# A change to a kernel

A Trainium2 kernel in Tile. Each change is traced through the code before it is run; then its result is given, and at the end why.

## The inputs

From the reference program:

~~~python
kernel_name = 'mk_adaln_ffn_d2_seqx_r2_0e5e32'
~~~

The reference program's inputs, by name, type and shape:

~~~text
x: float32 [32, 128, 1024]
itok_B_1_198: int32 [32]
itok_B_0_6: int32 [32]
L0_cond_weights: float32 [200, 128, 128]
L0_ffn_gate_w: float32 [64, 1024]
L0_ffn_wg: float32 [64, 1024, 384]
L0_ffn_wu: float32 [64, 1024, 384]
L0_ffn_wd: float32 [64, 384, 1024]
L1_cond_W: float32 [1024, 1024]
L1_cond_A: float32 [8, 16, 1024]
L1_cond_Bm: float32 [8, 1024, 16]
L1_cond_scalings: float32 [8]
L1_ffn_base_w: float32 [1024, 1024]
L1_ffn_base_b: float32 [1024]
L1_ffn_router_w: float32 [8, 1024]
L1_ffn_router_b: float32 [8]
L1_ffn_lora_A: float32 [8, 1024, 16]
L1_ffn_lora_B: float32 [8, 16, 1024]
~~~

## The kernel

This version passes the check below. Parts that the changes do not touch are left out, as marked.

~~~python
from contextlib import ExitStack
import concourse.bass as bass
import concourse.tile as tile
from concourse import mybir
from concourse.masks import make_identity
from concourse._compat import with_exitstack
F32 = mybir.dt.float32
I32 = mybir.dt.int32
U32 = mybir.dt.uint32
AF = mybir.ActivationFunctionType
ALU = mybir.AluOpType
AX = mybir.AxisListType
PSUM = bass.MemoryType.PSUM
DRAM = bass.MemoryType.DRAM
P = 128
NB = 32
NT = NB * P
H = 1024
HC = H // P
E = 64
K = 8
I = 384
IC = I // P
CAP = 256
NJ = CAP // P
LOW = -3.0e38
LORA_SCALING = 2.0
E2 = 8
R = 16
GB = 4
NX = E2 * R + E2
NO = H + NX
BLOCKS = [(0, 388), (388, 776), (776, NO)]
PIECES = [(0, 126), (126, 320), (320, 512)]
BW = 388
NS = BLOCKS[1][1]
NA = NX + R
HH = HC // 2
KC = HC + 2
NQP = NB // 2
Q = 32
NQ = P // Q
W4 = H // NQ
@with_exitstack
def kernel_body(
    ctx: ExitStack,
    tc: tile.TileContext,
    x: bass.AP,
    cond: bass.AP,
    adapter: bass.AP,
    cond_w: bass.AP,
    x_t: bass.AP,
    gate_w: bass.AP,
    wg: bass.AP,
    wu: bass.AP,
    wd: bass.AP,
    WB: bass.AP,
    AT: bass.AP,
    scal: bass.AP,
    head_w: bass.AP,
    base_b: bass.AP,
    router_b: bass.AP,
    lora_B: bass.AP,
    out: bass.AP,
):
    nc = tc.nc
    dram = ctx.enter_context(tc.tile_pool(name="dram", bufs=1, space=DRAM))
    const = ctx.enter_context(tc.tile_pool(name="const", bufs=1))
    comb = ctx.enter_context(tc.tile_pool(name="comb", bufs=1))
    hbuf = dram.tile([NT + P, H], F32, name="hbuf")
    ybuf = dram.tile([NT + P, H], F32, name="ybuf")
    ranks = dram.tile([E, NB + 1, 2, P], F32, name="ranks")
    cwbuf = dram.tile([P, HC, NS], F32, name="cwbuf")
    ident = const.tile([P, P], F32, name="ident")
    make_identity(nc, ident)
    ones = const.tile([P, P], F32, name="ones")
    nc.gpsimd.memset(ones, 1.0)
    tri = const.tile([P, P], F32, name="tri")
    nc.gpsimd.affine_select(
        tri, ones, pattern=[[1, P]], compare_op=ALU.is_ge, fill=0.0, base=0, channel_multiplier=-1
    )
    pcol = const.tile([P, 1], F32, name="pcol")
    nc.gpsimd.iota(
        pcol, pattern=[[0, 1]], base=0, channel_multiplier=1, allow_small_or_imprecise_dtypes=True
    )
    iota_t = const.tile([P, P], F32, name="iota_t")
    nc.gpsimd.iota(
        iota_t, pattern=[[1, P]], base=0, channel_multiplier=0, allow_small_or_imprecise_dtypes=True
    )
    row0 = const.tile([P, E], F32, name="row0")
    nc.gpsimd.iota(
        row0,
        pattern=[[NB + 1, E]],
        base=0,
        channel_multiplier=0,
        allow_small_or_imprecise_dtypes=True,
    )
    slotc = const.tile([P, NJ], F32, name="slotc")
    nc.gpsimd.iota(
        slotc,
        pattern=[[P, NJ]],
        base=0,
        channel_multiplier=1,
        allow_small_or_imprecise_dtypes=True,
    )
    quad = const.tile([P, 1], F32, name="quad")
    over = const.tile([P, NQ - 1], F32, name="over")
    for q in range(1, NQ):
        nc.vector.tensor_scalar(over[:, q - 1 : q], pcol, float(q * Q), None, ALU.is_ge)
    nc.vector.tensor_reduce(quad, over, AX.X, ALU.add)
    inquad = const.tile([P, 1], F32, name="inquad")
    nc.vector.tensor_scalar(inquad, quad, -float(Q), pcol, ALU.mult, ALU.add)
    qmask = const.tile([P, NQ], F32, name="qmask")
    nc.vector.tensor_scalar(qmask, iota_t[:, 0:NQ], quad, None, ALU.is_equal)
    spread = const.tile([P, P], F32, name="spread")
    nc.gpsimd.iota(
        spread,
        pattern=[[0, NQ], [1, Q]],
        base=0,
        channel_multiplier=0,
        allow_small_or_imprecise_dtypes=True,
    )
    nc.vector.tensor_scalar(spread, spread, inquad, None, ALU.is_equal)
    cond_i = const.tile([P, NB], I32, name="cond_i")
    nc.sync.dma_start(cond_i, cond.to_broadcast([P, NB]))
    cond_rows = const.tile([P, NB], I32, name="cond_rows")
    nc.vector.tensor_scalar(cond_rows, cond_i, float(P), pcol, ALU.mult, ALU.add)
    adapter_i = const.tile([P, NB], I32, name="adapter_i")
    scal_bc = const.tile([P, E2], F32, name="scal_bc")
    adapter_rows = const.tile([P, NB], I32, name="adapter_rows")
    adapter_f = const.tile([P, NB], F32, name="adapter_f")
    smask = const.tile([P, NB, E2], F32, name="smask")
    own = const.tile([P, HC], F32, name="own")
    far = const.tile([P, 1], F32, name="far")
    rb_bc = const.tile([P, E2], F32, name="rb_bc")
    G_sb = comb.tile([P, NO], F32, name="G_sb")
    wpool = ctx.enter_context(ExitStack())
    wts = wpool.enter_context(tc.tile_pool(name="wts", bufs=2, side="right"))
    fpool = ctx.enter_context(ExitStack())
    fs = fpool.enter_context(tc.tile_pool(name="fs", bufs=1))
    pf = fpool.enter_context(tc.tile_pool(name="pf", bufs=1, space=PSUM))
    slot_tok = fs.tile([P, E * NJ], I32, name="slot_tok")
    slot_w = fs.tile([P, E * NJ], F32, name="slot_w")
    slot_row = fs.tile([P, E * NJ * NQ], I32, name="slot_row")
    upto = fs.tile([P, E, NB], F32, name="upto")
    def head_block(n):
        lo, hi = BLOCKS[n]
        hw = wts.tile([P, HC * BW], F32, name=f"hw_{n}", tag="wg")
        hw = hw[:, 0 : HC * (hi - lo)].rearrange("p (j o) -> p j o", j=HC)
        sync.dma_start(hw, head_w[:, lo:hi].rearrange("(j p) o -> p j o", p=P))
        return hw
    def left_block(u, k, tag):
        wb = wts.tile([P, 3, HC, P], F32, name=f"WB_{u}_{k}", tag=tag)
        sync.dma_start(wb, WB[:, 3 * k : 3 * k + 3, :, :])
        return [wb[:, d, :, :] for d in range(3)]
    def multiplied(n, d, hw, left, pool, tag, pe):
        w = BLOCKS[n][1] - BLOCKS[n][0]
        pcw = pool.tile([P, 512], F32, name=f"pcw_{n}_{d}", tag=tag)[:, 0:w]
        for j in range(HC):
            if j == HC // 2:
                yield
            pe.matmul(pcw, left[d][:, j, :], hw[:, j, :], start=(j == 0), stop=(j == HC - 1))
        yield pcw
    def kept(ins):
        tc.keep_in_program_order(ins)
        return ins
    class InOrder:
        def __init__(self, engine):
            self.engine = engine
        def __getattr__(self, name):
            op = getattr(self.engine, name)
            return lambda *args, **kw: kept(op(*args, **kw))
# ... lines 173 to 175 left out
    def looked_up(es):
        n = len(es)
        u = es[0]
        some = upto[:, u : u + n, :]
        batch = fs.tile([P, n, NJ], F32, name=f"batch_{u}", tag="batch", bufs=3)
        rank = fs.tile([P, n, NJ], F32, name=f"rank_{u}", tag="rank", bufs=3)
        for j in range(NJ):
            past = fs.tile([P, n, NB], F32, name=f"past_{u}_{j}", tag="past")
            dve.tensor_scalar(past, some, slotc[:, j : j + 1], None, ALU.is_le)
            dve.tensor_reduce(batch[:, :, j], past, AX.X, ALU.add)
            dve.tensor_tensor(past, past, some, ALU.mult)
            dve.tensor_reduce(rank[:, :, j], past, AX.X, ALU.max)
            dve.tensor_scalar(
                rank[:, :, j], rank[:, :, j], -1.0, slotc[:, j : j + 1], ALU.mult, ALU.add
            )
        row = fs.tile([P, n, NJ], I32, name=f"row_{u}", tag="row", bufs=3)
        dve.tensor_tensor(
            row, batch, row0[:, u : u + n].unsqueeze(2).to_broadcast([P, n, NJ]), ALU.add
        )
        return {"u": u, "n": n, "batch": batch, "rank": rank, "row": row, "rk": None, "got": 0}
    def fetched(some, count):
        if some["rk"] is None:
            some["rk"] = fs.tile(
                [P, some["n"] * NJ, 2, P], F32, name=f"rkg_{some['u']}", tag="rkg", bufs=2
            )
        for s in range(some["got"], some["got"] + count):
            kept(
                nc.gpsimd.indirect_dma_start(
                    out=some["rk"][:, s, :, :].rearrange("p i t -> p (i t)"),
                    out_offset=None,
                    in_=ranks.rearrange("e b i t -> (e b) (i t)"),
                    in_offset=bass.IndirectOffsetOnAxis(
                        ap=some["row"][:, s // NJ, s % NJ : s % NJ + 1], axis=0
                    ),
                )
            )
        some["got"] += count
    def found(some, lo, hi):
        u = some["u"] + lo
        n = (hi - lo) * NJ
        flat = some["batch"][:, lo:hi, :].rearrange("p e j -> p (e j)")
        rank = some["rank"][:, lo:hi, :].rearrange("p e j -> p (e j)")
        rk = some["rk"][:, lo * NJ : hi * NJ, :, :]
        hit = fs.tile([P, n, P], F32, name=f"hit_{u}", tag="hit")
        place = fs.tile([P, n], F32, name=f"place_{u}", tag="place")
        dve.tensor_tensor(
            hit, rk[:, :, 0, :], rank.unsqueeze(2).to_broadcast([P, n, P]), ALU.is_le
        )
        dve.tensor_reduce(place, hit, AX.X, ALU.add)
        dve.tensor_tensor(
            hit,
            iota_t.unsqueeze(1).to_broadcast([P, n, P]),
            place.unsqueeze(2).to_broadcast([P, n, P]),
            ALU.is_equal,
        )
        dve.tensor_tensor(hit, hit, rk[:, :, 1, :], ALU.mult)
        mine = slice(u * NJ, u * NJ + n)
        dve.tensor_reduce(slot_w[:, mine], hit, AX.X, ALU.add)
        empty = fs.tile([P, n], F32, name=f"empty_{u}", tag="empty")
        dve.tensor_scalar(empty, flat, float(NB), pcol, ALU.is_equal, ALU.mult)
        dve.tensor_tensor(place, place, empty, ALU.add)
        tok = fs.tile([P, n], F32, name=f"tok_{u}", tag="tok")
        dve.scalar_tensor_tensor(tok, flat, float(P), place, ALU.mult, ALU.add)
        byq = fs.tile([P, n, NQ], F32, name=f"byq_{u}", tag="byq")
        dve.tensor_tensor(
            byq,
            tok.unsqueeze(2).to_broadcast([P, n, NQ]),
            qmask.unsqueeze(1).to_broadcast([P, n, NQ]),
            ALU.mult,
        )
        dve.tensor_copy(slot_tok[:, mine], tok)
        prow = pf.tile([P, 512], F32, name=f"prow_{u}", tag="prow")[:, 0 : n * NQ]
        pe.matmul(
            prow, spread, byq.rearrange("p s q -> p (s q)"), start=True, stop=True
        )
        some["prow"] = (slice(u * NJ * NQ, (u * NJ + n) * NQ), prow)
    def placed(some):
        rows, prow = some["prow"]
        dve.tensor_scalar(slot_row[:, rows], prow, float(NQ), quad, ALU.mult, ALU.add)
    quarters = hbuf.rearrange("n (a w) -> (n a) w", a=NQ)
    def gathered(e):
        halves = []
        for j in range(NJ):
            xin = fs.tile([P, NQ, W4], F32, name=f"xin_{e}_{j}", tag="xin", bufs=4)
            for q in range(NQ):
                s = (e * NJ + j) * NQ + q
                kept(
                    nc.gpsimd.indirect_dma_start(
                        out=xin[:, q, :],
                        out_offset=None,
                        in_=quarters,
                        in_offset=bass.IndirectOffsetOnAxis(
                            ap=slot_row[:, s : s + 1], axis=0
                        ),
                    )
                )
            halves.append(xin)
        return halves
    with (
        tc.tile_pool(name="a1", bufs=1) as a1,
        tc.tile_pool(name="a6", bufs=6) as a6,
        tc.tile_pool(name="a2", bufs=2) as a2,
        tc.tile_pool(name="pa_big", bufs=4, space=PSUM) as pa_big,
        tc.tile_pool(name="pa_sm", bufs=3, space=PSUM) as pa_sm,
    ):
        xs, xTs, ws = {}, {}, {}
        def loaded_turned(b):
            xTs[b] = a6.tile([P, HC, P], F32, name=f"xTb_{b}", tag="xTb", bufs=4)
            sync.dma_start(xTs[b].rearrange("p j c -> p (j c)"), x_t[b])
        def loaded_batch(b):
            ws[b] = a6.tile([P, P], F32, name=f"w_{b}", tag="w_b")
            pool.indirect_dma_start(
                out=ws[b],
                out_offset=None,
                in_=cond_w,
                in_offset=bass.IndirectOffsetOnAxis(ap=cond_rows[:, b : b + 1], axis=0),
            )
            xs[b] = a6.tile([P, H], F32, name=f"x_{b}", tag="x_t")
            sync.dma_start(xs[b], x[b])
        def scored(g):
            pxg = pa_sm.tile([P, GB, E], F32, name=f"pxg_{g}", tag="sm")
            for t in range(GB):
                xT_b = xTs.pop(g * GB + t)
                for j in range(HC):
                    pe.matmul(
                        pxg[:, t, :],
                        xT_b[:, j, :],
                        gw_sb[:, j, :],
                        start=(j == 0),
                        stop=(j == HC - 1),
                    )
            xg = a2.tile([P, GB, E], F32, name=f"xg_{g}", tag="xg")
            dve.tensor_copy(xg, pxg)
            for b in range((g + 1) * GB, min((g + 2) * GB, NB)):
                loaded_turned(b)
            return xg
        def mixed(b):
            rows = slice(b * P, (b + 1) * P)
            h_sb = a2.tile([P, H], F32, name=f"h_{b}", tag="h_sb", bufs=3)
            for n in range(2):
                cols = slice(n * 512, (n + 1) * 512)
                ph = pa_big.tile([P, 512], F32, name=f"ph_{b}_{n}", tag="big")
                pe.matmul(ph, ws[b], xs[b][:, cols], start=True, stop=True)
                if n == 0:
                    act.copy(h_sb[:, cols], ph)
                else:
                    dve.tensor_copy(h_sb[:, cols], ph)
            act.dma_start(hbuf[rows, :], h_sb)
        def carried(b):
            sync.dma_start(ybuf[b * P : (b + 1) * P, :], x[b])
        def logits(g, xg):
            plog = pa_sm.tile([P, GB, E], F32, name=f"plog_{g}", tag="sm")
            for t in range(GB):
                pe.matmul(plog[:, t, :], ws[g * GB + t], xg[:, t, :], start=True, stop=True)
            top = a2.tile([P, GB, K], F32, name=f"top_{g}", tag="top")
            left = a2.tile([P, GB, E], F32, name=f"left_{g}", tag="left")
            for t in range(GB):
                dve.max(top[:, t, :], plog[:, t, :])
                dve.match_replace(left[:, t, :], top[:, t, :], plog[:, t, :], LOW)
            nmax = a2.tile([P, GB], F32, name=f"nmax_{g}", tag="nmax")
            dve.tensor_scalar(nmax, top[:, :, 0], -1.0, None, ALU.mult)
            ex = a2.tile([P, GB, E], F32, name=f"ex_{g}", tag="ex")
            for t in range(GB):
                act.activation(ex[:, t, :], plog[:, t, :], AF.Exp, bias=nmax[:, t : t + 1])
            mask = a2.tile([P, GB, E], F32, name=f"mask_{g}", tag="mask")
            dve.tensor_scalar(mask, left, LOW, None, ALU.is_equal)
            return ex, mask
        def weights_of(g, ex, mask):
            wt = a2.tile([P, GB, E], F32, name=f"wt_{g}", tag="wt")
            dve.tensor_tensor(wt, ex, mask, ALU.mult)
            wsum = a2.tile([P, GB], F32, name=f"wsum_{g}", tag="wsum")
            dve.tensor_reduce(wsum, wt, AX.X, ALU.add)
            rsum = a2.tile([P, GB], F32, name=f"rsum_{g}", tag="rsum")
            dve.reciprocal(rsum, wsum)
            dve.tensor_tensor(wt, wt, rsum.unsqueeze(2).to_broadcast([P, GB, E]), ALU.mult)
            return wt
        def counted(g, mask, wt):
            rk_sb = a2.tile([E, GB, 2, P], F32, name=f"rk_{g}", tag="rk", bufs=1)
            for i in range(2):
                prk = pa_sm.tile([E, 2, 2, P], F32, name=f"prk_{g}_{i}", tag="sm")
                for t in range(2):
                    pe.matmul(prk[:, t, 0, :], mask[:, 2 * i + t, :], tri, start=True, stop=True)
                    pe.matmul(prk[:, t, 1, :], wt[:, 2 * i + t, :], ident, start=True, stop=True)
                act.copy(rk_sb[:, 2 * i : 2 * i + 2, :, :], prk)
            act.dma_start(ranks[:, g * GB : (g + 1) * GB, :, :], rk_sb)
            pcnt = pa_sm.tile([P, GB, E], F32, name=f"pcnt_{g}", tag="sm")
            pe.matmul(pcnt, ones, mask, start=True, stop=True)
            for t in range(GB):
                b = g * GB + t
                if b == 0:
                    dve.tensor_copy(upto[:, :, b], pcnt[:, t, :])
                else:
                    dve.tensor_tensor(upto[:, :, b], upto[:, :, b - 1], pcnt[:, t, :], ALU.add)
        def combined(n, d):
            lo, hi = BLOCKS[n]
            halves = multiplied(n, d, hws[n], lefts, pa_big, "big", pe)
            next(halves)
            yield
            pcw = next(halves)
            if d < HC:
                cw = fs.tile([P, BW], F32, name=f"cw_{n}_{d}", tag="cw", bufs=3)[:, 0 : hi - lo]
                act.copy(cw, pcw)
                act.dma_start(cwbuf[:, d, lo:hi], cw)
            else:
                act.copy(G_sb[:, lo:hi], pcw)
            yield
        gw_sb = a1.tile([P, HC, E], F32, name="gw_sb")
        loaded_turned(0)
        sync.dma_start(gw_sb.rearrange("p j e -> p (j e)"), gate_w)
        for b in range(1, GB):
            loaded_turned(b)
        for b in range(6):
            loaded_batch(b)
        zeros = a1.tile([P, 256], F32, name="zeros")
        dve.memset(zeros, 0.0)
        pad = a1.tile([E, 2, P], F32, name="pad")
        dve.memset(pad[:, 0, :], float(NT))
        dve.memset(pad[:, 1, :], 0.0)
        NG = NB // GB
        rest = [(0, d) for d in range(HC + 1)]
        xg = scored(0)
        hws = {0: head_block(0)}
        lefts = left_block("a", 0, "wd")
        for g in range(NG):
            ex, mask = logits(g, xg)
            for t in range(GB):
                b = g * GB + t
                mixed(b)
                if t == 1:
                    wt = weights_of(g, ex, mask)
                if b + 6 < NB:
                    loaded_batch(b + 6)
                if b >= 8:
                    carried(b - 8)
            if g == NG - 2:
                for buf in (hbuf, ybuf):
                    act.dma_start(
                        buf[NT : NT + P, :].rearrange("p (n c) -> p n c", c=256),
                        zeros.unsqueeze(1).to_broadcast([P, H // 256, 256]),
                    )
                act.dma_start(ranks[:, NB, :, :], pad)
            for _ in range((0, 1, 1, 1, 1, 1, 2, 2)[g]):
                for _ in combined(*rest.pop(0)):
                    pass
            if g + 1 < NG:
                xg = scored(g + 1)
                if g == 0:
                    lefts += left_block("a", 1, "wd")
                    lefts += left_block("a", 2, "wu")
                if g == 4:
                    hws[1] = head_block(1)
            counted(g, mask, wt)
        part = {0: looked_up([0, 1, 2, 3])}
        fetched(part[0], 4 * NJ)
        for b in range(NB - 8, NB):
            carried(b)
        gathers = {}
        for d in range(HC + 1):
            step = combined(1, d)
            next(step)
            if d == 2:
                found(part[0], 0, 1)
                placed(part[0])
                gathers[0] = gathered(0)
            elif d == 3:
                found(part[0], 1, 2)
                placed(part[0])
                gathers[1] = gathered(1)
            elif d == 4:
                found(part[0], 2, 4)
                part[1] = looked_up([4, 5, 6, 7])
                fetched(part[1], 4 * NJ)
            next(step)
    nc.sync.dma_start(adapter_i, adapter.to_broadcast([P, NB]))
    nc.sync.dma_start(scal_bc, scal.to_broadcast([P, E2]))
    dve.tensor_scalar(adapter_rows, adapter_i, float(P), pcol, ALU.mult, ALU.add)
    dve.tensor_copy(adapter_f, adapter_i)
    dve.tensor_tensor(
        smask,
        adapter_f.unsqueeze(2).to_broadcast([P, NB, E2]),
        iota_t[:, 0:E2].unsqueeze(1).to_broadcast([P, NB, E2]),
        ALU.is_equal,
    )
    dve.tensor_tensor(
        smask, smask, scal_bc.unsqueeze(1).to_broadcast([P, NB, E2]), ALU.mult
    )
    dve.tensor_scalar(own, iota_t[:, 0:HC], float(Q), inquad, ALU.mult, ALU.add)
    dve.tensor_scalar(far, quad, float(W4), None, ALU.mult)
    dve.tensor_scalar(own, own, far, None, ALU.add)
    nc.sync.dma_start(rb_bc, router_b.to_broadcast([P, E2]))
    with (
        tc.tile_pool(name="b1", bufs=1, reuse_waits="tile") as b1,
        tc.tile_pool(name="b2", bufs=2, reuse_waits="tile") as b2,
        tc.tile_pool(name="b3", bufs=3, reuse_waits="tile") as b3,
        tc.tile_pool(name="pb_s", bufs=4, space=PSUM, reuse_waits="tile") as pb_s,
        tc.tile_pool(name="pb_o", bufs=2, space=PSUM, reuse_waits="tile") as pb_o,
    ):
        def columns(e, halves):
            xT = b2.tile([P, HC, CAP], F32, name=f"xT_{e}", tag="xT")
            for j in range(NJ):
                dve.transpose(
                    xT[:, :, j * P : (j + 1) * P].rearrange("p j (q r) -> p q j r", r=Q),
                    halves[j].rearrange("p q (j c) -> p q j c", c=Q),
                )
            return xT
        def loaded(e):
            wg_sb = wts.tile([P, HC * BW], F32, name=f"wg_{e}", tag="wg")
            nc.sync.dma_start(wg_sb[:, 0 : HC * I], wg[e])
            wg_sb = wg_sb[:, 0 : HC * I].rearrange("p (j i) -> p j i", j=HC)
            wu_sb = wts.tile([P, HC, I], F32, name=f"wu_{e}", tag="wu")
            nc.sync.dma_start(wu_sb.rearrange("p j i -> p (j i)"), wu[e])
            wd_sb = wts.tile([P, IC, H], F32, name=f"wd_{e}", tag="wd")
            nc.sync.dma_start(wd_sb.rearrange("p i h -> p (i h)"), wd[e])
            return wg_sb, wu_sb, wd_sb
        def weight_sums(e, wg_sb, wu_sb, right):
            b11, b21 = wg_sb[:, 0:HH, :], wg_sb[:, HH:HC, :]
            b12, b22 = wu_sb[:, 0:HH, :], wu_sb[:, HH:HC, :]
            t1, t2, t4 = (
                b1.tile([P, HH, I], F32, name=f"t{k}_{e}", tag=f"t{k}") for k in (1, 2, 4)
            )
            right.update({1: b11, 2: b21, 3: b22, 4: t4, 5: t1, 6: t2, 7: b12})
            yield dve.tensor_tensor(t1, b12, b11, ALU.subtract)
            yield dve.tensor_tensor(b12, b22, b12, ALU.subtract)
            yield dve.tensor_tensor(t2, b22, t1, ALU.subtract)
            yield dve.tensor_tensor(t4, b21, t2, ALU.subtract)
        def token_sums(e, xT, left):
            a11, a12 = xT[:, 0:HH, 0:P], xT[:, HH:HC, 0:P]
            a21, a22 = xT[:, 0:HH, P:CAP], xT[:, HH:HC, P:CAP]
            s1, s2, s4 = (
                b1.tile([P, HH, P], F32, name=f"s{k}_{e}", tag=f"s{k}") for k in (1, 2, 4)
            )
            left.update({1: a11, 2: a12, 3: s4, 4: a22, 5: s1, 6: s2, 7: a21})
            yield dve.tensor_tensor(s1, a21, a22, ALU.add)
            yield dve.tensor_tensor(a21, a11, a21, ALU.subtract)
            yield dve.tensor_tensor(s2, s1, a11, ALU.subtract)
            yield dve.tensor_tensor(s4, a12, s2, ALU.subtract)
        def product(e, k, left, right):
            bank = pb_s.tile([P, 512], F32, name=f"pp_{e}_{k}", tag="pp")[:, 0:I]
            for j in range(HH):
                nc.tensor.matmul(
                    bank, left[k][:, j, :], right[k][:, j, :], start=(j == 0), stop=(j == HH - 1)
                )
            return bank
        def added(e, name, one, other):
            out = b1.tile([P, I], F32, name=f"{name}_{e}", tag=name)
            dve.tensor_tensor(out, one, other, ALU.add)
            return out
        def first_product(e, left, right):
            p1 = b1.tile([P, I], F32, name=f"p1_{e}", tag="p1", bufs=2)
            nc.scalar.copy(p1, product(e, 1, left, right))
            return p1
        def sigmoid(e, name, gate):
            h = b1.tile([P, I], F32, name=f"{name}_{e}", tag=name)
            nc.scalar.activation(h, gate, AF.Sigmoid)
            return h
        def gated(e, p1, left, right, tokens, weights):
            u2 = added(e, "u2", p1, product(e, 6, left, right))
            p5 = product(e, 5, left, right)
# ... lines 534 to 556 left out
        def turned(e, j, h):
            pt = pb_o.tile([P, 4, P], F32, name=f"pth_{e}_{j}", tag="pth", bufs=1)
            for i in range(IC):
                nc.tensor.transpose(pt[:, i, :], h[:, i * P : (i + 1) * P], ident)
            hT = b2.tile([P, IC, P], F32, name=f"hTb_{e}_{j}", tag="hTb")
            nc.scalar.copy(hT, pt[:, 0:IC, :])
            return hT
        fetch, find, place, look = {}, {0: 1}, {1: 1}, {}
# ... lines 565 to 571 left out
        left, right = {}, {}
        for _ in weight_sums(0, *mine[:2], right):
            pass
        xT = columns(0, gathers[0])
        for _ in token_sums(0, xT, left):
# ... lines 577 to 579 left out
        for e in range(E):
# ... lines 581 to 597 left out
            for j in range(NJ):
                s = e * NJ + j
                o_sb = b3.tile([P, H], F32, name=f"o_{e}_{j}", tag="o_sb")
                for n in range(2):
                    cols = slice(n * 512, (n + 1) * 512)
                    po = pb_o.tile([P, 512], F32, name=f"po_{e}_{j}_{n}", tag="po")
# ... lines 604 to 631 left out
    c1 = ctx.enter_context(tc.tile_pool(name="c1", bufs=1, reuse_waits="tile"))
    c2 = ctx.enter_context(tc.tile_pool(name="c2", bufs=2, reuse_waits="tile"))
    pc_p = ctx.enter_context(tc.tile_pool(name="pc_p", bufs=4, space=PSUM, reuse_waits="tile"))
    pc_x = ctx.enter_context(tc.tile_pool(name="pc_x", bufs=1, space=PSUM, reuse_waits="tile"))
    pc_t = ctx.enter_context(tc.tile_pool(name="pc_t", bufs=2, space=PSUM, reuse_waits="tile"))
    BM = c1.tile([P, KC, 2, 512], F32, name="BM")
    pxw = [c1.tile([P, HC, NA], F32, name=f"pxw_{i}") for i in range(2)]
    chan = c1.tile([P, 2, 512], F32, name="chan")
    nc.gpsimd.iota(
        chan.rearrange("p n c -> p (n c)"),
        pattern=[[1, H]],
        base=0,
        channel_multiplier=0,
        allow_small_or_imprecise_dtypes=True,
    )
    t1, t2, t4 = (c1.tile([P, KC // 2, 512], F32, name=f"ts{k}") for k in (1, 2, 4))
    def rows_of(k):
        return BM.rearrange("p (c k) n w -> p k c n w", k=2)[:, k]
    def map_sums(lo, hi):
        b11, b12 = rows_of(0)[:, :, 0, lo:hi], rows_of(0)[:, :, 1, lo:hi]
        b21, b22 = rows_of(1)[:, :, 0, lo:hi], rows_of(1)[:, :, 1, lo:hi]
        dve.tensor_tensor(t1[:, :, lo:hi], b12, b11, ALU.subtract)
        dve.tensor_tensor(t2[:, :, lo:hi], b22, t1[:, :, lo:hi], ALU.subtract)
        dve.tensor_tensor(b12, b22, b12, ALU.subtract)
        dve.tensor_tensor(t4[:, :, lo:hi], b21, t2[:, :, lo:hi], ALU.subtract)
# ... lines 657 to 665 left out
    def with_ones(d, lo, hi, src):
        dve.scalar_tensor_tensor(
            BM[:, d, :, lo:hi], chan[:, :, lo:hi], own[:, d : d + 1], src, ALU.is_equal, ALU.add
        )
    def loaded_x1(q, side):
        rows = ybuf[q * 2 * P : (q + 1) * 2 * P, :]
        xq = side.tile([P, 2 * NQ, W4], F32, name=f"xq_{q}", tag="xq", bufs=1)
        for a in range(NQ):
            nc.sync.dma_start(
                xq[a * Q : (a + 1) * Q, :, :],
                rows[:, a * W4 : (a + 1) * W4].rearrange("(q r) w -> r q w", r=Q),
            )
        return xq
    def own_maps(q):
        ab = c2.tile([P, 2, HC * R], F32, name=f"ab_{q}", tag="ab")
        for t in range(2):
            b = 2 * q + t
            pool.indirect_dma_start(
                out=ab[:, t, :],
                out_offset=None,
                in_=AT,
                in_offset=bass.IndirectOffsetOnAxis(ap=adapter_rows[:, b : b + 1], axis=0),
            )
        return ab
    def turned_x1(q, xq, side):
        X = side.tile([P, KC, 2 * P], F32, name=f"X_{q}", tag="X", bufs=1)
        for t in range(2):
            dve.transpose(
                X[:, 0:HC, t * P : (t + 1) * P].rearrange("p j (q r) -> p q j r", r=Q),
                xq[:, t * NQ : (t + 1) * NQ, :].rearrange("p q (j c) -> p q j c", c=Q),
            )
        return X
    def inner(q, X, ab):
        px = pc_x.tile([P, 2, NA], F32, name=f"px_{q}", tag="px")
# ... lines 700 to 711 left out
        pxs = c2.tile([P, 2, NX], F32, name=f"pxs_{q}", tag="pxs")
        act.copy(pxs, px[:, :, 0:NX])
        xm = c2.tile([P, 2, E2, R], F32, name=f"xm_{q}", tag="xm")
# ... lines 715 to 721 left out
    def turned_in(q, X, chunk, m):
        pt = pc_t.tile([P, 2, P], F32, name=f"pt_{q}_{chunk}", tag="pt")
        for t in range(2):
            pe.transpose(pt[:, t, :], m[:, t].rearrange("p e r -> p (e r)"), ident)
        act.copy(X[:, chunk, :], pt.rearrange("p t c -> p (t c)"))
    def corrected(q, X, pxs):
        pg = pc_x.tile([P, 2, NX], F32, name=f"pg_{q}", tag="pg")
        for t in range(2):
            pe.matmul(
                pg[:, t, :],
                X[:, HC + 1, t * P : (t + 1) * P],
                G_sb[:, 0:NX],
                start=True,
                stop=True,
            )
        return pg
    def routed(q, pxs, pg):
        dve.tensor_tensor(pxs, pxs, pg, ALU.add)
        lg = c2.tile([P, 2, E2], F32, name=f"lg_{q}", tag="lg")
# ... lines 741 to 743 left out
        nmax = c2.tile([P, 2], F32, name=f"nmaxc_{q}", tag="nmaxc")
        dve.tensor_reduce(nmax, lg, AX.X, ALU.max, negate=True)
        ex = c2.tile([P, 2, E2], F32, name=f"exc_{q}", tag="exc")
        top = c2.tile([P, 2, 8], F32, name=f"topc_{q}", tag="topc")
        idx = c2.tile([P, 2, 8], U32, name=f"idxc_{q}", tag="idxc")
# ... lines 749 to 753 left out
        idxf = c2.tile([P, 2, 2], F32, name=f"idxfc_{q}", tag="idxfc")
        dve.tensor_copy(idxf, idx[:, :, 0:2])
        tsum = c2.tile([P, 2], F32, name=f"tsumc_{q}", tag="tsumc")
        dve.tensor_reduce(tsum, top[:, :, 0:2], AX.X, ALU.add)
        rtop = c2.tile([P, 2], F32, name=f"rtopc_{q}", tag="rtopc")
        dve.reciprocal(rtop, tsum)
        gv = c2.tile([P, 2, 2], F32, name=f"gv_{q}", tag="gv")
# ... lines 761 to 768 left out
        pick = c2.tile([P, 2, 2, E2], F32, name=f"pick_{q}", tag="pick")
# ... lines 770 to 779 left out
        gate = c2.tile([P, 2, E2], F32, name=f"gate_{q}", tag="gate")
        dve.tensor_tensor(gate, pick[:, :, 0, :], pick[:, :, 1, :], ALU.add)
        mid = c2.tile([P, 2, E2, R], F32, name=f"mid_{q}", tag="mid")
# ... lines 783 to 789 left out
    def token_sums2(q, X):
        A = X.rearrange("p (c k) t -> p k c t", k=2)
        a11, a12 = A[:, 0, :, 0:P], A[:, 1, :, 0:P]
        a21, a22 = A[:, 0, :, P : 2 * P], A[:, 1, :, P : 2 * P]
        s1, s2, s4 = (
            c1.tile([P, KC // 2, P], F32, name=f"ss{k}_{q}", tag=f"ss{k}") for k in (1, 2, 4)
        )
        dve.tensor_tensor(s1, a21, a22, ALU.add)
        dve.tensor_tensor(s2, s1, a11, ALU.subtract)
        dve.tensor_tensor(a21, a11, a21, ALU.subtract)
        dve.tensor_tensor(s4, a12, s2, ALU.subtract)
        return {1: a11, 2: a12, 3: s4, 4: a22, 5: s1, 6: s2, 7: a21}
    hw = head_block(2)
    lefts = left_block("b", 0, "wu") + left_block("b", 1, "wd")
# ... lines 804 to 823 left out
    for d in range(HC + 1):
        _, pcw = multiplied(2, d, hw, lefts, pc_p, "pp", pe)
# ... lines 826 to 834 left out
        elif d == 3:
            X = turned_x1(0, xq, c1)
# ... lines 837 to 846 left out
    left = token_sums2(0, X)
    wpool.close()
    c3 = ctx.enter_context(tc.tile_pool(name="c3", bufs=1, side="right", reuse_waits="tile"))
    bias = c3.tile([P, 2, 512], F32, name="bias")
# ... lines 851 to 853 left out
    for q in range(NQP):
# ... lines 855 to 857 left out
        def product2(k):
            bank = pc_p.tile([P, 512], F32, name=f"pr_{u}_{k}", tag="pp")
            for c in range(KC // 2):
                pe.matmul(
                    bank, left[k][:, c, :], right[k][:, c, :], start=(c == 0), stop=(c == KC // 2 - 1)
                )
            return bank
        def summed(name, one, other, out=None):
            if out is None:
                out = c3.tile([P, 512], F32, name=f"{name}_{u}", tag=name)
            dve.tensor_tensor(out, one, other, ALU.add)
            return out
        o = [c3.tile([P, H], F32, name=f"out{t}_{u}", tag=f"out{t}", bufs=2) for t in range(2)]
        rows = [slice((2 * q + t) * P, (2 * q + t + 1) * P) for t in range(2)]
        if more:
            X = turned_x1(q + 1, xq, side)
# ... lines 874 to 890 left out
        summed("c12", u4, product2(3), o[0][:, 512:H])
        nc.sync.dma_start(out[rows[0], :], o[0])
        if more:
            turned_in(q + 1, X, HC, mid)
        p4 = product2(4)
        if more:
            left = token_sums2(q + 1, X)
        summed("c21", u3, p4, o[1][:, 0:512])
        nc.sync.dma_start(out[rows[1], :], o[1])
def kernel(
    x,
    itok_B_1_198,
    itok_B_0_6,
    L0_cond_weights,
    L0_ffn_gate_w,
    L0_ffn_wg,
    L0_ffn_wu,
# ... lines 908 to 918 left out
):
# ... lines 920 to 922 left out
    a = np.asarray
    base = a(L1_ffn_base_w).T
    head = np.concatenate(
        [a(L1_ffn_lora_A).transpose(1, 0, 2).reshape(H, E2 * R), a(L1_ffn_router_w).T]
        + [base[:, n * 512 + lo : n * 512 + hi] for lo, hi in PIECES for n in range(2)],
        axis=1,
    )
    def by_quarter(v):
        return v.reshape(NQ, HC, Q, -1).transpose(0, 2, 1, 3).reshape(P, HC, -1)
    lefts = np.concatenate(
        [
            a(L1_cond_W).reshape(HC, P, NQ, HC, Q).transpose(1, 3, 0, 2, 4).reshape(P, HC, HC, P),
            a(L1_cond_Bm).transpose(1, 0, 2).reshape(HC, P, 1, P).transpose(1, 2, 0, 3),
        ],
        axis=1,
    )
    ins = {
        "x": a(x),
        "cond": a(itok_B_1_198).reshape(1, NB),
        "adapter": a(itok_B_0_6).reshape(1, NB),
        "cond_w": a(L0_cond_weights).reshape(-1, P),
        "x_t": a(x).reshape(NB, P, HC, P).transpose(0, 3, 2, 1).reshape(NB, P, H),
        "gate_w": a(L0_ffn_gate_w).reshape(E, HC, P).transpose(2, 1, 0).reshape(P, -1),
        "wg": np.stack([by_quarter(v) for v in a(L0_ffn_wg)]).reshape(E, P, -1),
        "wu": np.stack([by_quarter(v) for v in a(L0_ffn_wu)]).reshape(E, P, -1),
        "wd": a(L0_ffn_wd).reshape(E, IC, P, H).transpose(0, 2, 1, 3).reshape(E, P, -1),
        "WB": lefts,
        "AT": np.stack([by_quarter(v.T) for v in a(L1_cond_A)]).reshape(E2 * P, -1),
        "scal": a(L1_cond_scalings).reshape(1, -1),
        "head_w": head,
        "base_b": a(L1_ffn_base_b).reshape(1, H),
        "router_b": a(L1_ffn_router_b).reshape(1, E2),
        "lora_B": a(L1_ffn_lora_B).reshape(-1, H),
    }
    nc = bacc.Bacc("TRN2", target_bir_lowering=False, num_devices=1)
    arrays, args = {}, []
    for name, v in ins.items():
        v = np.ascontiguousarray(v)
        arrays[f"in_{name}"] = v
        args.append(
            nc.dram_tensor(
# ... lines 964 to 966 left out
    args.append(nc.dram_tensor("out_y", (NT, H), F32, kind="ExternalOutput").ap())
    with tile.TileContext(nc) as tc:
        kernel_body(tc, *args)
    r = run_bass_kernel_spmd(nc, [arrays], core_ids=[0])
    return r.results[0]["out_y"].reshape(NB, P, H)
~~~

## The check

Each version is built for the chip and then run in the instruction-level simulator with its race detector on. The run must end, and the outputs must be finite and agree with the reference within bounds. A version can fail by a data race, a semaphore race, a deadlock, NaN or inf, wrong values, a read of memory that it has not written, or a refusal by the build. The simulator fills memory that was never written with NaN and refuses most reads of bytes that still belong to an earlier tile. Tile gives a tile its slot at its first write; tiles of one tag take their slots in the order in which the code first writes them, while other ready work may be reordered; a deadlock over slots is found when the kernel is built.

## Change 1, to the kernel above

~~~diff
--- before.py
+++ after.py
@@ -49,7 +49,7 @@
     cond: bass.AP,
     adapter: bass.AP,
     cond_w: bass.AP,
-    x_t: bass.AP,
+    x_q: bass.AP,
     gate_w: bass.AP,
     wg: bass.AP,
     wu: bass.AP,
@@ -75,10 +75,6 @@
     make_identity(nc, ident)
     ones = const.tile([P, P], F32, name="ones")
     nc.gpsimd.memset(ones, 1.0)
-    tri = const.tile([P, P], F32, name="tri")
-    nc.gpsimd.affine_select(
-        tri, ones, pattern=[[1, P]], compare_op=ALU.is_ge, fill=0.0, base=0, channel_multiplier=-1
-    )
     pcol = const.tile([P, 1], F32, name="pcol")
     nc.gpsimd.iota(
         pcol, pattern=[[0, 1]], base=0, channel_multiplier=1, allow_small_or_imprecise_dtypes=True
@@ -110,6 +106,14 @@
     nc.vector.tensor_reduce(quad, over, AX.X, ALU.add)
     inquad = const.tile([P, 1], F32, name="inquad")
     nc.vector.tensor_scalar(inquad, quad, -float(Q), pcol, ALU.mult, ALU.add)
+    mytok = const.tile([P, 1], F32, name="mytok")
+    nc.vector.tensor_scalar(mytok, inquad, float(NQ), quad, ALU.mult, ALU.add)
+    upon = const.tile([P, P], F32, name="upon")
+    nc.vector.tensor_scalar(upon, iota_t, mytok, None, ALU.is_ge)
+    order = const.tile([P, P], F32, name="order")
+    nc.vector.tensor_scalar(order, iota_t, mytok, None, ALU.is_equal)
+    qrow = const.tile([P, 1], F32, name="qrow")
+    nc.vector.tensor_scalar(qrow, quad, float(P), None, ALU.mult)
     qmask = const.tile([P, NQ], F32, name="qmask")
     nc.vector.tensor_scalar(qmask, iota_t[:, 0:NQ], quad, None, ALU.is_equal)
     spread = const.tile([P, P], F32, name="spread")
@@ -236,10 +240,12 @@
         dve.tensor_tensor(place, place, empty, ALU.add)
         tok = fs.tile([P, n], F32, name=f"tok_{u}", tag="tok")
         dve.scalar_tensor_tensor(tok, flat, float(P), place, ALU.mult, ALU.add)
+        quarter = fs.tile([P, n], F32, name=f"quarter_{u}", tag="quarter")
+        dve.scalar_tensor_tensor(quarter, flat, float(NQ * P), place, ALU.mult, ALU.add)
         byq = fs.tile([P, n, NQ], F32, name=f"byq_{u}", tag="byq")
         dve.tensor_tensor(
             byq,
-            tok.unsqueeze(2).to_broadcast([P, n, NQ]),
+            quarter.unsqueeze(2).to_broadcast([P, n, NQ]),
             qmask.unsqueeze(1).to_broadcast([P, n, NQ]),
             ALU.mult,
         )
@@ -251,7 +257,7 @@
         some["prow"] = (slice(u * NJ * NQ, (u * NJ + n) * NQ), prow)
     def placed(some):
         rows, prow = some["prow"]
-        dve.tensor_scalar(slot_row[:, rows], prow, float(NQ), quad, ALU.mult, ALU.add)
+        dve.tensor_scalar(slot_row[:, rows], prow, qrow, None, ALU.add)
     quarters = hbuf.rearrange("n (a w) -> (n a) w", a=NQ)
     def gathered(e):
         halves = []
@@ -278,10 +284,7 @@
         tc.tile_pool(name="pa_big", bufs=4, space=PSUM) as pa_big,
         tc.tile_pool(name="pa_sm", bufs=3, space=PSUM) as pa_sm,
     ):
-        xs, xTs, ws = {}, {}, {}
-        def loaded_turned(b):
-            xTs[b] = a6.tile([P, HC, P], F32, name=f"xTb_{b}", tag="xTb", bufs=4)
-            sync.dma_start(xTs[b].rearrange("p j c -> p (j c)"), x_t[b])
+        xs, ws, hTs, hqs, plogs, tops, lefts_of, exs, masks, wts_of = ({} for _ in range(10))
         def loaded_batch(b):
             ws[b] = a6.tile([P, P], F32, name=f"w_{b}", tag="w_b")
             pool.indirect_dma_start(
@@ -290,74 +293,73 @@
                 in_=cond_w,
                 in_offset=bass.IndirectOffsetOnAxis(ap=cond_rows[:, b : b + 1], axis=0),
             )
-            xs[b] = a6.tile([P, H], F32, name=f"x_{b}", tag="x_t")
-            sync.dma_start(xs[b], x[b])
-        def scored(g):
-            pxg = pa_sm.tile([P, GB, E], F32, name=f"pxg_{g}", tag="sm")
-            for t in range(GB):
-                xT_b = xTs.pop(g * GB + t)
-                for j in range(HC):
-                    pe.matmul(
-                        pxg[:, t, :],
-                        xT_b[:, j, :],
-                        gw_sb[:, j, :],
-                        start=(j == 0),
-                        stop=(j == HC - 1),
-                    )
-            xg = a2.tile([P, GB, E], F32, name=f"xg_{g}", tag="xg")
-            dve.tensor_copy(xg, pxg)
-            for b in range((g + 1) * GB, min((g + 2) * GB, NB)):
-                loaded_turned(b)
-            return xg
-        def mixed(b):
-            rows = slice(b * P, (b + 1) * P)
-            h_sb = a2.tile([P, H], F32, name=f"h_{b}", tag="h_sb", bufs=3)
-            for n in range(2):
-                cols = slice(n * 512, (n + 1) * 512)
-                ph = pa_big.tile([P, 512], F32, name=f"ph_{b}_{n}", tag="big")
-                pe.matmul(ph, ws[b], xs[b][:, cols], start=True, stop=True)
-                if n == 0:
-                    act.copy(h_sb[:, cols], ph)
-                else:
-                    dve.tensor_copy(h_sb[:, cols], ph)
-            act.dma_start(hbuf[rows, :], h_sb)
+            xs[b] = a6.tile([P, HC, P], F32, name=f"x_{b}", tag="x_q")
+            sync.dma_start(xs[b].rearrange("p j c -> p (j c)"), x_q[b])
         def carried(b):
             sync.dma_start(ybuf[b * P : (b + 1) * P, :], x[b])
-        def logits(g, xg):
-            plog = pa_sm.tile([P, GB, E], F32, name=f"plog_{g}", tag="sm")
+        def mixed(b):
+            hT = a2.tile([P, HC, P], F32, name=f"hT_{b}", tag="hT", bufs=4)
+            x_b, w_b = xs.pop(b), ws.pop(b)
+            for n in range(2):
+                ph = pa_big.tile([P, HH, P], F32, name=f"ph_{b}_{n}", tag="big")
+                for j in range(HH):
+                    pe.matmul(ph[:, j, :], x_b[:, n * HH + j, :], w_b, start=True, stop=True)
+                act.copy(hT[:, n * HH : (n + 1) * HH, :], ph)
+            hTs[b] = hT
+        def as_rows(b):
+            hqs[b] = a2.tile([P, NQ, HC, Q], F32, name=f"hq_{b}", tag="hq", bufs=3)
+            dve.transpose(
+                hqs[b].rearrange("p b j c -> p j b c"),
+                hTs[b].rearrange("p j (b i) -> p j b i", i=Q),
+            )
+        def stored(b):
+            act.dma_start(
+                hbuf[b * P : (b + 1) * P, :], hqs.pop(b).rearrange("p b j c -> p (b j c)")
+            )
+        def logits(b):
+            g, t = divmod(b, GB)
+            if t == 0:
+                plogs[g] = pa_sm.tile([P, GB, E], F32, name=f"plog_{g}", tag="sm")
+            hT = hTs[b]
+            for j in range(HC):
+                pe.matmul(
+                    plogs[g][:, t, :],
+                    hT[:, j, :],
+                    gw_sb[:, j, :],
+                    start=(j == 0),
+                    stop=(j == HC - 1),
+                )
+        def topped(b):
+            g, t = divmod(b, GB)
+            if t == 0:
+                tops[g] = a2.tile([P, GB, K], F32, name=f"top_{g}", tag="top")
+                lefts_of[g] = a2.tile([P, GB, E], F32, name=f"left_{g}", tag="left")
+            dve.max(tops[g][:, t, :], plogs[g][:, t, :])
+            dve.match_replace(lefts_of[g][:, t, :], tops[g][:, t, :], plogs[g][:, t, :], LOW)
+            if t == GB - 1:
+                nmax = a2.tile([P, GB], F32, name=f"nmax_{g}", tag="nmax")
+                dve.tensor_scalar(nmax, tops[g][:, :, 0], -1.0, None, ALU.mult)
+                masks[g] = a2.tile([P, GB, E], F32, name=f"mask_{g}", tag="mask")
+                dve.tensor_scalar(masks[g], lefts_of[g], LOW, None, ALU.is_equal)
+                exs[g] = nmax
+        def powers(g):
+            nmax = exs[g]
+            exs[g] = a2.tile([P, GB, E], F32, name=f"ex_{g}", tag="ex")
             for t in range(GB):
-                pe.matmul(plog[:, t, :], ws[g * GB + t], xg[:, t, :], start=True, stop=True)
-            top = a2.tile([P, GB, K], F32, name=f"top_{g}", tag="top")
-            left = a2.tile([P, GB, E], F32, name=f"left_{g}", tag="left")
-            for t in range(GB):
-                dve.max(top[:, t, :], plog[:, t, :])
-                dve.match_replace(left[:, t, :], top[:, t, :], plog[:, t, :], LOW)
-            nmax = a2.tile([P, GB], F32, name=f"nmax_{g}", tag="nmax")
-            dve.tensor_scalar(nmax, top[:, :, 0], -1.0, None, ALU.mult)
-            ex = a2.tile([P, GB, E], F32, name=f"ex_{g}", tag="ex")
-            for t in range(GB):
-                act.activation(ex[:, t, :], plog[:, t, :], AF.Exp, bias=nmax[:, t : t + 1])
-            mask = a2.tile([P, GB, E], F32, name=f"mask_{g}", tag="mask")
-            dve.tensor_scalar(mask, left, LOW, None, ALU.is_equal)
-            return ex, mask
-        def weights_of(g, ex, mask):
+                act.activation(
+                    exs[g][:, t, :], plogs[g][:, t, :], AF.Exp, bias=nmax[:, t : t + 1]
+                )
+        def weights_of(g):
             wt = a2.tile([P, GB, E], F32, name=f"wt_{g}", tag="wt")
-            dve.tensor_tensor(wt, ex, mask, ALU.mult)
+            dve.tensor_tensor(wt, exs[g], masks[g], ALU.mult)
             wsum = a2.tile([P, GB], F32, name=f"wsum_{g}", tag="wsum")
             dve.tensor_reduce(wsum, wt, AX.X, ALU.add)
             rsum = a2.tile([P, GB], F32, name=f"rsum_{g}", tag="rsum")
             dve.reciprocal(rsum, wsum)
             dve.tensor_tensor(wt, wt, rsum.unsqueeze(2).to_broadcast([P, GB, E]), ALU.mult)
-            return wt
-        def counted(g, mask, wt):
-            rk_sb = a2.tile([E, GB, 2, P], F32, name=f"rk_{g}", tag="rk", bufs=1)
-            for i in range(2):
-                prk = pa_sm.tile([E, 2, 2, P], F32, name=f"prk_{g}_{i}", tag="sm")
-                for t in range(2):
-                    pe.matmul(prk[:, t, 0, :], mask[:, 2 * i + t, :], tri, start=True, stop=True)
-                    pe.matmul(prk[:, t, 1, :], wt[:, 2 * i + t, :], ident, start=True, stop=True)
-                act.copy(rk_sb[:, 2 * i : 2 * i + 2, :, :], prk)
-            act.dma_start(ranks[:, g * GB : (g + 1) * GB, :, :], rk_sb)
+            wts_of[g] = wt
+        def counted(g):
+            mask, wt = masks[g], wts_of[g]
             pcnt = pa_sm.tile([P, GB, E], F32, name=f"pcnt_{g}", tag="sm")
             pe.matmul(pcnt, ones, mask, start=True, stop=True)
             for t in range(GB):
@@ -366,6 +368,15 @@
                     dve.tensor_copy(upto[:, :, b], pcnt[:, t, :])
                 else:
                     dve.tensor_tensor(upto[:, :, b], upto[:, :, b - 1], pcnt[:, t, :], ALU.add)
+            for i in range(2):
+                rk_sb = a2.tile([E, 2, 2, P], F32, name=f"rk_{g}_{i}", tag="rk")
+                prk = pa_sm.tile([E, 2, 2, P], F32, name=f"prk_{g}_{i}", tag="sm")
+                for t in range(2):
+                    pe.matmul(prk[:, t, 0, :], mask[:, 2 * i + t, :], upon, start=True, stop=True)
+                    pe.matmul(prk[:, t, 1, :], wt[:, 2 * i + t, :], order, start=True, stop=True)
+                act.copy(rk_sb, prk)
+                two = slice(g * GB + 2 * i, g * GB + 2 * i + 2)
+                act.dma_start(ranks[:, two, :, :], rk_sb)
         def combined(n, d):
             lo, hi = BLOCKS[n]
             halves = multiplied(n, d, hws[n], lefts, pa_big, "big", pe)
@@ -379,52 +390,71 @@
             else:
                 act.copy(G_sb[:, lo:hi], pcw)
             yield
+        loaded_batch(0)
         gw_sb = a1.tile([P, HC, E], F32, name="gw_sb")
-        loaded_turned(0)
         sync.dma_start(gw_sb.rearrange("p j e -> p (j e)"), gate_w)
-        for b in range(1, GB):
-            loaded_turned(b)
-        for b in range(6):
+        for b in range(1, 6):
             loaded_batch(b)
         zeros = a1.tile([P, 256], F32, name="zeros")
         dve.memset(zeros, 0.0)
         pad = a1.tile([E, 2, P], F32, name="pad")
         dve.memset(pad[:, 0, :], float(NT))
         dve.memset(pad[:, 1, :], 0.0)
-        NG = NB // GB
         rest = [(0, d) for d in range(HC + 1)]
-        xg = scored(0)
-        hws = {0: head_block(0)}
-        lefts = left_block("a", 0, "wd")
-        for g in range(NG):
-            ex, mask = logits(g, xg)
-            for t in range(GB):
-                b = g * GB + t
-                mixed(b)
-                if t == 1:
-                    wt = weights_of(g, ex, mask)
-                if b + 6 < NB:
-                    loaded_batch(b + 6)
-                if b >= 8:
-                    carried(b - 8)
-            if g == NG - 2:
+        copies = iter(range(NB))
+        def some_rows():
+            for _ in combined(*rest.pop(0)):
+                pass
+        for b in range(NB):
+            mixed(b)
+            if b >= 1:
+                as_rows(b - 1)
+                stored(b - 1)
+            if b >= 2:
+                logits(b - 2)
+            if b >= 3:
+                topped(b - 3)
+            g, t = divmod(b - 7, GB)
+            if t == 0 and g >= 0:
+                powers(g)
+                weights_of(g)
+            elif t == 1 and g >= 0:
+                counted(g)
+            if b + 6 < NB:
+                loaded_batch(b + 6)
+            if b == 2:
+                hws = {0: head_block(0)}
+                lefts = left_block("a", 0, "wd")
+            if b == 5:
+                lefts += left_block("a", 1, "wd")
+            if b == 9:
+                lefts += left_block("a", 2, "wu")
+            if b == 22:
+                hws[1] = head_block(1)
+            for _ in range(2 if b in (12, 16, 20, 24) else int(b >= 4)):
+                carried(next(copies))
+            if b in (8, 11, 14, 17, 20, 23, 26):
+                some_rows()
+            if b == 25:
                 for buf in (hbuf, ybuf):
                     act.dma_start(
                         buf[NT : NT + P, :].rearrange("p (n c) -> p n c", c=256),
                         zeros.unsqueeze(1).to_broadcast([P, H // 256, 256]),
                     )
                 act.dma_start(ranks[:, NB, :, :], pad)
-            for _ in range((0, 1, 1, 1, 1, 1, 2, 2)[g]):
-                for _ in combined(*rest.pop(0)):
-                    pass
-            if g + 1 < NG:
-                xg = scored(g + 1)
-                if g == 0:
-                    lefts += left_block("a", 1, "wd")
-                    lefts += left_block("a", 2, "wu")
-                if g == 4:
-                    hws[1] = head_block(1)
-            counted(g, mask, wt)
+        logits(NB - 2)
+        counted(NB // GB - 2)
+        as_rows(NB - 1)
+        stored(NB - 1)
+        topped(NB - 3)
+        topped(NB - 2)
+        some_rows()
+        logits(NB - 1)
+        topped(NB - 1)
+        powers(NB // GB - 1)
+        weights_of(NB // GB - 1)
+        some_rows()
+        counted(NB // GB - 1)
         part = {0: looked_up([0, 1, 2, 3])}
         fetched(part[0], 4 * NJ)
         for b in range(NB - 8, NB):
@@ -940,9 +970,9 @@
         "x": a(x),
         "cond": a(itok_B_1_198).reshape(1, NB),
         "adapter": a(itok_B_0_6).reshape(1, NB),
-        "cond_w": a(L0_cond_weights).reshape(-1, P),
-        "x_t": a(x).reshape(NB, P, HC, P).transpose(0, 3, 2, 1).reshape(NB, P, H),
-        "gate_w": a(L0_ffn_gate_w).reshape(E, HC, P).transpose(2, 1, 0).reshape(P, -1),
+        "cond_w": a(L0_cond_weights).reshape(-1, Q, NQ).transpose(0, 2, 1).reshape(-1, P),
+        "x_q": a(x).reshape(NB, P, NQ, HC, Q).transpose(0, 1, 3, 2, 4).reshape(NB, P, H),
+        "gate_w": by_quarter(a(L0_ffn_gate_w).T).reshape(P, -1),
         "wg": np.stack([by_quarter(v) for v in a(L0_ffn_wg)]).reshape(E, P, -1),
         "wu": np.stack([by_quarter(v) for v in a(L0_ffn_wu)]).reshape(E, P, -1),
         "wd": a(L0_ffn_wd).reshape(E, IC, P, H).transpose(0, 2, 1, 3).reshape(E, P, -1),
~~~

### Trace

1. Hunks in order.
 - The argument `x_t` becomes `x_q`.
 - `tri` goes. `mytok`, `upon`, `order` and `qrow` come into `const`.
 - `found` gains `quarter`, and `byq` is built from it.
 - `placed` adds `qrow` instead of multiplying by NQ and adding `quad`.
 - `loaded_turned`, `scored` and the row-wise `mixed` go. `mixed` now makes `hT` (4 buffers), `as_rows` makes `hq` (3 buffers), and `stored` writes `hbuf`.
 - Gate logits come from `hT`. `topped`, `powers`, `weights_of` and `counted` are split over a loop on b. `rk` becomes two half tiles.
 - `carried` takes its index from `copies`.
 - On the host, `cond_w`, `x_q` and `gate_w` are permuted.

2. Does the host order match `mixed`? `x_q[b,p,j,a*32+c]` is x at channel a*256+j*32+c. `cond_w` column a*32+r holds original column 4r+a. `pe.matmul(ph[:, j, :], x_b[:, n * HH + j, :], w_b)` gives out[channel, position] = sum over p of x*w, the old product turned. Position m holds token 4*(m%32)+m//32. `mytok = inquad*NQ + quad` is the same number. Each `ph` is 4*128 fp32 = 2 KiB, one bank. Each j has its own start and stop; by the Trainium skill's PSUM page a start clears bits and not data, so earlier j results stay.

3. Does `as_rows` put the bytes where `placed` looks? For each 32x32 block, hq[a*32+i, b, j, c] = hT[a*32+c, j, b*32+i], which is token 4i+b at channel 256a+32j+c. The store sends partition a*32+i to row blk*128+a*32+i, with quarter b. Its index in `quarters` is (blk*128+32a+i)*4+b = blk*512+128a+(4i+b), or blk*512+128a+token. `quarter` is flat*512+place, and `qrow` is quad*128. They agree: block 5, token 6, quarter 2 gives i=1, b=2, so (640+64+1)*4+2 = 2822 and 2560+256+6 = 2822.

4. Do empty slots stay in bounds? Batch is 32, pad ranks are 4096, so place starts at 0 and becomes pcol, 0 to 127. `quarter` is 16384+p, and with `qrow` it reaches 16384+384+127 = 16895. `hbuf` has 4224*4 = 16896 quarter rows. The last 512 are zeroed by the act DMA at b=25. `slot_tok` still uses `tok`, unchanged for `ybuf`. Values stay far below 2^24, and `spread` picks one term per output.

5. Are ranks in token order? `upon[k,m]` is m >= mytok[k], so the product with `mask` is the inclusive count by token, as `tri` gave. `order` carries each weight to its token column. `found` compares against `iota_t` and needs just that. Both operands have K=128 and are written in the preamble.

6. Gate contraction: `by_quarter(gate_w.T)` puts channel a*256+j*32+c at partition a*32+c, chunk j, the same as `hT`. The eight matmuls of each t close before the next t starts in the `plogs[g]` bank, so the bits of a finished group no longer matter. Gating the mixed h is algebraically the old order of products.

7. Loop counts by hand.
 - b=0: `mixed(0)`. b=1: `as_rows(0)`. b=2: `logits(0)`. b=3: `topped(0)`. b=6: `topped(3)` makes `exs[0]`. b=7: `powers(0)`, `weights_of(0)`. b=8: `counted(0)`.
 - b=16: `mixed(16)`, `logits(14)`, `topped(13)`; divmod(9,4) gives t=1, so `counted(2)`.
 - b=31: `logits(29)`, `topped(28)`, and divmod(24,4) gives `powers(6)`. The tail adds logits 30 and 31, topped 29 to 31, counted 6 and 7, and powers 7. Nothing is missed; negative b-7 is stopped by `g >= 0`.
 - `some_rows` runs 7 times in the loop and twice after, 9 = HC+1. Lefts arrive at b=2, 5 and 9, before d=0, 3 (b=17) and 6 (b=26). `hws[1]` comes at b=22, before `combined(1, d)`.

8. Does `next(copies)` run out? b=4..31 is 28 calls plus 4 extra, exactly 32. The later `for b in range(NB - 8, NB)` still copies blocks 24 to 31 again. Is that a hazard? Both write the same x into the same `ybuf` rows, and `ybuf` is a Tile DRAM tile whose write-after-write is tracked. Both precede the expert phase in the code. It is redundant traffic with equal bytes.

9. PSUM tag `sm`, 3 slots. `plog_0` is written at b=2, `plog_1` at b=6. `plog_0` is last read by `powers(0)` at b=7. At b=8 `pcnt_0`, `prk_0_0` and `prk_0_1` need slots while only `plog_1` is live, so two slots circulate. Does `prk` land on `plog_1`, whose last read is at b=11? Only with fixed rotation; Tile takes a slot from the free pool, so it takes the released one. `plog_2` at b=10 finds a slot once the `prk` copies end. At the tail `counted(6)` runs with only `plog_7` live. `big` holds 4 banks, and its readers are the act copies that come earlier in code. 4+3+`prow` is 8 banks, as before.

10. SBUF reuse. `hT_b` is read at b+1 and b+2, and its slot is next wanted at b+4. `hq_b` is stored right after it is made, and 3 slots serve it. `x_q` and `w_b` have 6 slots, and `loaded_batch(b + 6)` follows `mixed(b)`. `mask_g` is made at 4g+6 and last read at 4g+8, with `mask_{g+2}` at 4g+14. `nmax`, `ex`, `wt`, `top` and `left` are shorter. Every slot wait points to code traced earlier, so the kept engine orders form no cycle.

11. Neighbours and legality. `dve.transpose` has 4-D views [P,8,4,32] with a strided output of 128-byte runs, fp32 in SBUF, the same kind of shapes as `columns`. The stored `rearrange` is contiguous. `prow` is the one PSUM input of `placed`, with a [P,1] fp32 scalar. `upon` and `order` depend on `mytok` on the same engine, and Tile adds that wait. No printed line still reads `tri`, `xTs` or `NG`.

12. Space. In the first phase 16384 (`xTb`), 12288 (`h_sb`) and 2048 (`xg`) leave; 16384 (`hT`) and 12288 (`hq`) come; `rk` is even. `const` grows by 512 plus two small columns, `fs` by one small tile, so this phase shrinks. Later phases grow by about 0.6 KiB. Their total cannot be formed because lines of `gated`, `routed` and others are left out. This is the remaining doubt.

13. `gated`, `inner`, `kernel` and `routed` are partly left out. The printed parts take the same inputs as before: `slot_w`, `slot_tok`, and gathered rows with unchanged meaning.

14. Weighing: no fault follows from the printed lines. The riskiest new access is the quarter gather from the rearranged `hbuf`, closed by `quarter` with `qrow` in step 3. Next are the longer-lived `plog` banks, closed by the free pool in step 9. The forecast is a pass.

Verdict before the run: it passes the check (chance of passing: 88 in 100).

### Result

The version passed the check. It also gave the right result on a Trainium2 chip.

## Why change 1 passed

A near version read memory that it had not written, or went out of bounds:

~~~text
RuntimeError: Attempt to read data for sbuf tensor upto_128 (id: 35) accessed memory that's uninitialized
~~~

From that version to this one:

~~~diff
--- before.py
+++ after.py
@@ -444,4 +444,5 @@
                 act.dma_start(ranks[:, NB, :, :], pad)
         logits(NB - 2)
+        counted(NB // GB - 2)
         as_rows(NB - 1)
         stored(NB - 1)
~~~

The place most easily broken is the delayed pipeline's tail. In the loop `counted(g)` fires when `divmod(b - 7, GB)` gives t == 1, so at b = 8 + 4g. Group 5 is counted at b = 28. Group 6 would need b = 32, beyond the last trip 31, and only `powers(6)` and `weights_of(6)` happen, at b = 31. The tail line `counted(NB // GB - 2)` supplies group 6 before `counted(NB // GB - 1)` handles group 7.

The near version lacks exactly that line. Nothing then writes `upto[:, :, b]` for b = 24 to 27. `counted(7)` begins at b = 28 with `upto[:, :, b - 1]`, column 27, never written. `looked_up` would read columns 24 to 27 as well. The message names `upto` as uninitialized. The first reader is likely the add in `counted(7)`, since it precedes `looked_up` on the same engine; the message does not name the pair. The rule, that a read of never-written memory like this one of `upto` is refused, comes from the stated check and the message. Blocks 24 to 27 of `ranks` would also stay unwritten.

In the passing version columns 0 to 31 are all written, each after its predecessor. The new row order holds too: `quarter` plus `qrow` gives the same index as the store into `hbuf`.

The trace in hindsight. The forecast was right. Step 7 decided it: it lists "counted 6 and 7" in the tail and finds nothing missed, though it does not say that `upto` is the running sum at stake. Step 10 is false in "`nmax`, `ex`, `wt`, `top` and `left` are shorter": `top` and `left` run from b = 4g+3 to 4g+6, three trips, against two for `mask` (4g+6 to 4g+8). Their next use of the slot is at 4g+11, so the conclusion stands. The other numbers recount correctly. The result settles the space doubt of step 12 and the slot question of step 9, which rested on the free pool. Step 13 rested on lines left out.

To carry over. When a grouped loop is turned into a delayed pipeline, solve each stage's firing condition for every group and check that the tail supplies each call beyond the last trip, in order, above all where a stage reads its own previous column.
